# A change to a kernel

A Trainium2 kernel in raw Bass. Each change is traced through the code before it is run; then its result is given, and at the end why.

## The inputs

From the reference program:

~~~python
kernel_name = 'mk_xattn_ffn_d1_seqx_r4_8b2873'
~~~

The reference program's inputs, by name, type and shape:

~~~text
x: float32 [32, 128, 256]
ctx_768: float32 [32, 128, 192]
L0_xattn_Wq: float32 [256, 256]
L0_xattn_bq: float32 [256]
L0_xattn_Wk: float32 [192, 256]
L0_xattn_bk: float32 [256]
L0_xattn_Wv: float32 [192, 256]
L0_xattn_bv: float32 [256]
L0_xattn_Wo: float32 [256, 256]
L0_xattn_bo: float32 [256]
L0_ffn_clip_x: float32 [1]
L0_ffn_clip_down: float32 [1]
L0_ffn_w_gate: float32 [704, 256]
L0_ffn_w_up: float32 [704, 256]
L0_ffn_w_down: float32 [256, 704]
~~~

## The kernel

This version passes the check below. Parts that the changes do not touch are left out, as marked.

~~~python
import math
from contextlib import ExitStack
import concourse.bass as bass
from concourse import mybir
F32 = mybir.dt.float32
BF16 = mybir.dt.bfloat16
I16 = mybir.dt.int16
ALU = mybir.AluOpType
ACT = mybir.ActivationFunctionType
AX = mybir.AxisListType
P = 128
B, S, C = 32, 128, 256
CK = 192
CK2 = CK - P
H, D = 16, 16
I = 704
M6 = 6
LASTM = I - 5 * P
KC = C // P
CLAMP = 10000.0
LOW = 60.0
FLOOR = math.exp(-LOW)
QMAX = 127.0
EPS = 1e-5
ROUND = 12582912.0
G = 4
GT = G * P
NG = B // G
LATE = B - 1
BEGIN, END = -6, B - 1
class Ix:
    def __init__(self, c, i=None, n=B):
        self.c, self.i, self.n = c, i, n
    def __add__(self, k):
        return Ix(self.c + k, self.i, self.n)
    def __sub__(self, k):
        return self + -k
    @property
    def par(self):
        return self.c % 2
    def there(self):
        return self.i is not None or 0 <= self.c < self.n
    def count(self, per=1, more=1):
        k = per * self.c + more
        return k if self.i is None else self.i * (2 * per) + k
    def pair_count(self, per, more=0):
        k = per * (self.c // 2) + more
        return k if self.i is None else self.i * per + k
    def of(self, ap, width=1):
        if self.i is None:
            return ap[:, self.c * width:(self.c + 1) * width]
        return ap[:, bass.ds(self.i * (2 * width) + self.c * width, width)]
    def rows(self, dram, width=1, more=0, n=1):
        k = self.c * width + more
        return dram[k:k + n] if self.i is None else dram[bass.ds(self.i * (2 * width) + k, n)]
def wait(eng, sem, value):
    if not isinstance(value, int) or value > 0:
        eng.wait_ge(sem, value)
def batch_steps(step):
    for b in range(BEGIN, END):
        step(Ix(b))
def xattn_ffn(nc, x, ctxT, Wq, Wk, Wv, Wo, vectors, w_gate, w_up, w_down, consts, out):
    with ExitStack() as stack:
        def sb(name, shape, dt=F32):
            return stack.enter_context(nc.sbuf_tensor(name, shape, dt))
        def pb(name, shape, dt=F32):
            return stack.enter_context(nc.psum_tensor(name, shape, dt))
        def sem(name):
            return stack.enter_context(nc.semaphore(name))
        X = sb("X", [P, B, C])
        consts_sb = sb("consts_sb", [P, P + 4])
        ident = consts_sb[:, 0:P]
        headmask = consts_sb[:, P:P + 4]
        evenodd = sb("evenodd", [P, 2])
        own_rows = sb("own_rows", [P, 2])
        spare_row = sb("spare_row", [P, KC, 2])
        ident_bf = sb("ident_bf", [P, P], BF16)
        ones = sb("ones", [P, P])
        vectors_sb = sb("vectors_sb", [P, 2 + KC + C])
        clip_sb = vectors_sb[:, 0:2]
        bq_sb = vectors_sb[:, 2:2 + KC]
        bo_sb = vectors_sb[:, 2 + KC:].rearrange("p (o c) -> p o c", o=1)
        clip_exp = sb("clip_exp", [P, 2])
        sigq = sb("sigq", [P, 2])
        minus_half = sb("minus_half", [P, 1])
        Z = sb("Z", [P, B, C])
        ZMAX = sb("ZMAX", [P, B])
        down_diag = sb("down_diag", [P, KC, P])
        wdmax = sb("wdmax", [P, KC, 3])
        wgT = sb("wgT", [P, KC, M6 * P], BF16)
        wuT = sb("wuT", [P, KC, M6 * P], BF16)
        wdT = sb("wdT", [P, M6, C], BF16)
        wscale = sb("wscale", [P, 3, M6])
        winv = sb("winv", [P, 3, M6])
        small = sb("small", [P, 16])
        round_sb = sb("round_sb", [P, 2])
        eps_sb = sb("eps_sb", [P, 1])
        wdrow = sb("wdrow", [P, C])
        gate_scale = sb("gate_scale", [P, M6])
        up_scale = sb("up_scale", [P, M6])
        hs = sb("hs", [P, M6])
        HMAX = sb("HMAX", [P, M6, NG])
        HMAXS = sb("HMAXS", [P, M6, NG])
        spread_diag = sb("spread_diag", [P, P])
        ps_s = pb("ps_s", [P, 4, 512])
        ps_g = [pb(f"ps_g{k}", [P, 512]) for k in range(4)]
        BANK_A, BANK_B, BANK_C, BANK_D = ps_g
        ps_o = ps_s[:, 0, :]
        ps_up = (ps_s[:, 1, :], ps_s[:, 2, :], ps_s[:, 3, :])
        ps_gate = (BANK_A, BANK_B)
        ps_t = (BANK_C, BANK_D)
        s = {n: sem(n) for n in (
            "consts_in vectors_in wk_in wq_in wv_in wo_in ctx0_in ctx1_in x0_in x1_in wg_in wu_in wd_in out0_done out1_done "
            "pe_s pe_m pe_st pe_pv pe_k pe_xt pe_v pe_q pe_wo "
            "dve_init dve_max dve_m dve_qa dve_clip dve_o dve_rc dve_at dve_divided dve_x1 dve_st1 dve_st2 dve_mv1 dve_mv2 "
            "dve_zmax dve_small dve_w dve_neg dve_wmax dve_wscale dve_wq dve_part dve_scales dve_xc dve_h dve_hs dve_hmax dve_h16 "
            "dve_hq dve_y dve_xr dve_xqT dve_res "
            "pool_clip act_exp act_neg act_km act_xt act_v act_q act_misc act_w16 act_wT act_xr act_silu act_silu5 "
            "act_up act_h1 act_xqT "
            "pool_init pool_less1 pool_less2 pool_eps1 pool_rs1 pool_ka xh_done pool_bo pool_attn pool_eps2 pool_rs2 z_done "
            "pool_h pool_y pool_xc "
            "pe_small pe_wT pe_xqT pe_gate pe_up pe_shared pe_y").split()}
        with ExitStack() as phase_a:
            def sba(name, shape, dt=F32):
                return phase_a.enter_context(nc.sbuf_tensor(name, shape, dt))
# ... lines 126 to 146 left out
            shifts = sba("shifts", [P, 2 * P + 16])
            vaug = [sba(f"vaug{k}", [P, H, 32]) for k in range(2)]
            mx = sba("mx", [P, 4, 4])
            pT = [sba(f"pT{k}", [P, 4, 512]) for k in range(2)]
            o32 = sba("o32", [P, H, 32])
            rc = sba("rc", [P, H])
            attn = sba("attn", [P, H, D])
            attnT = sba("attnT", [P, KC, P])
            wg_f = sba("wg_f", [P, M6, C])
            wu_f = sba("wu_f", [P, M6, C])
            wg_i = sba("wg_i", [P, M6, C], I16)
            wu_i = sba("wu_i", [P, M6, C], I16)
            wg_q = sba("wg_q", [P, M6, C], BF16)
            wu_q = sba("wu_q", [P, M6, C], BF16)
        Hb = sb("Hb", [P, NG, 5, GT])
        Hb5 = sb("Hb5", [P, NG // 2, GT])
        with ExitStack() as phase_b:
            def sbb(name, shape, dt=F32):
                return phase_b.enter_context(nc.sbuf_tensor(name, shape, dt))
            wd_f = sbb("wd_f", [P, KC, M6 * P])
            wd_i = sbb("wd_i", [P, KC, M6 * P], I16)
            wd_q = sbb("wd_q", [P, KC, M6 * P], BF16)
            xs16 = [sbb(f"xs16{k}", [P, G, C], I16) for k in range(2)]
            xs = [sbb(f"xs{k}", [P, G, C], BF16) for k in range(2)]
            xqT = [sbb(f"xqT{k}", [P, KC, GT], BF16) for k in range(2)]
            upc = [sbb(f"upc{k}", [P, GT]) for k in range(3)]
        h16 = [sb(f"h16{k}", [P, 5, GT], I16) for k in range(2)]
        h165 = sb("h165", [P, GT], I16)
        hq = [sb(f"hq{k}", [P, 5, GT], BF16) for k in range(2)]
        hq5 = sb("hq5", [P, GT], BF16)
        y = [[sb(f"y{k}{h}", [P, 2, C]) for h in range(2)] for k in range(2)]
        TENANTS = {
            "A": [("T0", 0, "act_neg", 4, 1), ("PV", -1, "dve_o", 1, 1)],
            "B": [("T1", 0, "act_neg", 4, 2), ("K", 2, "act_km", 2, 2)],
            "C": [("T2", 0, "act_neg", 4, 3), ("Q", 2, "act_q", 1, 1)],
            "D": [("T3", 0, "act_neg", 4, 4), ("V", 1, "act_v", 1, 1)],
        }
        BANK_M, BANK_XT, BANK_WO, BANK_SPARE = [ps_s[:, k, :] for k in range(4)]
        def head(w, j):
            return 8 * (j // 2) + 2 * w + j % 2
        block = stack.enter_context(nc.Block())
        def gate_or_up_load(eng, w_dram, w_sb, landed):
            eng.dma_start(w_sb[:, 0:5, :], w_dram[0:5 * P, :].rearrange("(m p) c -> p m c", p=P)) \
               .then_inc(s[landed], 16)
            for half in (0, LASTM):
                eng.dma_start(w_sb[half:half + LASTM, 5, :], w_dram[5 * P:I, :]) \
                   .then_inc(s[landed], 16)
        def down_load(eng):
            wd = w_down.rearrange("(k p) i -> p k i", p=P)
            eng.dma_start(wd_f[:, :, 0:I], wd).then_inc(s["wd_in"], 16)
            eng.dma_start(wd_f[:, :, I:I + LASTM], wd[:, :, 5 * P:I]).then_inc(s["wd_in"], 16)
        WEIGHT_CHUNKS = [[(kind, m) for m in ms] for kind in range(3) for ms in ((0, 1, 2, 3), (4, 5))]
        def turned(n):
            bank, emptied, count = ((BANK_XT, "dve_max", B), (BANK_SPARE, "dve_max", B),
                                    (BANK_C[:, :], "dve_neg", 2), (BANK_D[:, :], "dve_neg", 2),
                                    (BANK_M, "dve_o", B - 1), (BANK_SPARE, "act_wT", 2))[n]
            return bank.bitcast(BF16), emptied, count
        early = (LATE - 1) % 2
# ... lines 205 to 208 left out
        MAXIMA = {0: [(0, m) for m in range(6)], 1: [(1, 0), (1, 1)], 2: [(1, 2)], 3: [(1, 3)], 4: [(1, 4)], 5: [(1, 5)]}
        MAXIMA.update({8 + m: [(2, m)] for m in range(6)})
        SCALED = {7: (0, 0), 8: (0, 3), 13: (1, 0), 14: (1, 3), 19: (2, 0), 26: (2, 3)}
        ROUNDED = {9: 0, 15: 1, 27: 2}
        STRIPS = [bank[:, :] for bank in ps_g]
        GP, OWN = ((1, 3), (1, 3, 4)), ((0, 2, 4), (0, 2))
        def gp_count(g):
            return 5 * (g // 2) + (2 if g % 2 else 0)
        def up_read(i):
            g, m = divmod(i, 5)
            if m in GP[g % 2]:
                return "act_up", gp_count(g) + GP[g % 2].index(m) + 1
            return "dve_h", 5 * g - gp_count(g) + OWN[g % 2].index(m) + 1
        def multiplied(g, m):
            if m in GP[g % 2]:
                return "pool_h", gp_count(g) + GP[g % 2].index(m) + 1
            return "dve_h", 5 * g - gp_count(g) + OWN[g % 2].index(m) + 1
        def one(ap):
            return ap.rearrange("p (o t) -> p o t", o=1)
        def hidden(g, m):
            return Hb[:, g, m, :] if m < 5 else Hb5[:, g // 2, :]
        def group(ap, g):
            return ap[:, G * g:G * (g + 1), :]
        def spread_max(eng, nth):
            eng.wait_ge(s["dve_part"], nth)
            eng.matmul(ps_o[:, 256:256 + P], ones[:, :], spread_diag[:, :], start=True, stop=True) \
               .then_inc(s["pe_small"], 1)
        NINIT = 9
        NCONST = 6
        @block.sync
        def _(eng):
            def load_x(b):
                wait(eng, s[f"x{b.par}_in"], (b - 2).pair_count(16, 16))
                eng.dma_start(b.of(X), b.rows(x).rearrange("o t c -> t o c")).then_inc(s[f"x{b.par}_in"], 16)
            def load_wo():
                rows = Wo.rearrange("(c k v e d) n -> c e v d k n", c=2, k=2, v=2, e=2)
                for c in range(2):
                    for e in range(2):
                        for v in range(2):
                            at = 64 * c + 32 * e + 16 * v
                            eng.dma_start(wo[at:at + 16, :, :], rows[c, e, v]).then_inc(s["wo_in"], 16)
            def load_ctx(b):
                wait(eng, s["pe_v"], (b - 2).count())
                src = b.rows(ctxT)
                eng.dma_start(ctx[b.par][:, 0:1, :], src[:, 0:P, :].rearrange("o c t -> c o t")) \
                   .then_inc(s[f"ctx{b.par}_in"], 16)
                eng.dma_start(ctx[b.par][0:CK2, 1:2, :], src[:, P:CK, :].rearrange("o c t -> c o t")) \
                   .then_inc(s[f"ctx{b.par}_in"], 16)
            def step(b):
                if b.i is None and b.c < 0:
                    return
                if (b + 6).there():
                    load_x(b + 6)
                if (b + 2).there():
                    load_ctx(b + 2)
                if b.i is None and b.c == 0:
                    gate_or_up_load(eng, w_up, wu_f, "wu_in")
                if b.i is None and b.c == 1:
                    load_wo()
                if b.i is None and b.c == 2:
                    down_load(eng)
            load_x(Ix(0))
            load_ctx(Ix(0))
            load_x(Ix(1))
            load_ctx(Ix(1))
            for b in (2, 3, 4):
                load_x(Ix(b))
            gate_or_up_load(eng, w_gate, wg_f, "wg_in")
            load_x(Ix(5))
            batch_steps(step)
            for g in range(NG):
                for half in range(2):
                    if (g, half) == (NG - 1, 1):
                        break
                    added = "dve_res" if half or g == NG - 1 else "pool_y"
                    eng.wait_ge(s[added], NG if g == NG - 1 else g + 1)
                    at = G * g + 2 * half
                    eng.dma_start(out[at:at + 2].rearrange("o t c -> t o c"),
                                  y[g % 2][half][:, :, :]).then_inc(s[f"out{g % 2}_done"], 16)
            for t in range(2):
                eng.wait_ge(s["dve_res"], NG + 1 + t)
                eng.dma_start(out[B - 2 + t], y[(NG - 1) % 2][1][:, t, :]).then_inc(s[f"out{(NG - 1) % 2}_done"], 16)
            for par in range(2):
                eng.wait_ge(s[f"out{par}_done"], 32 * (NG // 2) + 16 * par)
        @block.tensor
        def _(eng):
            def keep_busy(bank, stationary, moving, times):
                for _ in range(times):
                    eng.matmul(bank[:, :], stationary, moving, start=True, stop=True)
            eng.wait_ge(s["pool_init"], 2)
            keep_busy(BANK_A, ones[:, :], vaug[0][:, :, :].rearrange("p h d -> p (h d)"), 2)
            keep_busy(BANK_A[:, 0:P], ones[:, :], ones[:, :], 1)
            eng.wait_ge(s["consts_in"], 16)
            eng.wait_ge(s["dve_init"], 2)
            def tenant(b, name, bank):
                chain = TENANTS[bank]
                at, step = [t[0] for t in chain].index(name), b
                while True:
                    at -= 1
                    if at < 0:
# ... lines 309 to 316 left out
            def project_keys(b):
# ... lines 318 to 324 left out
                for c in range(KC):
                    eng.matmul(BANK_B[:, c * P:(c + 1) * P], wk[:, 0, c * P:(c + 1) * P],
                               ctx[n.par][:, 0, :], start=True, stop=False)
                    mm = eng.matmul(BANK_B[:, c * P:(c + 1) * P], wk[0:CK2 + 1, 1, c * P:(c + 1) * P],
                                    ctx[n.par][0:CK2 + 1, 1, :], start=False, stop=True)
                mm.then_inc(s["pe_k"], 1)
            def project_queries(b):
# ... lines 332 to 343 left out
            def project_values(b):
                n = b + 1
                if not n.there():
                    return
                tenant(b, "V", "D")
                if n.i is None and n.c == 0:
                    eng.wait_ge(s["wv_in"], 32)
                eng.matmul(BANK_D[:, 0:C], ctx[n.par][:, 0, :], wv[:, 0, :], start=True, stop=False)
                eng.matmul(BANK_D[:, 0:C], ctx[n.par][0:CK2 + 1, 1, :], wv[0:CK2 + 1, 1, :],
                           start=False, stop=True).then_inc(s["pe_v"], 1)
            def turn_rows(b, bank=BANK_XT):
                n = b + 2
                if not n.there():
                    return
                wait(eng, s["xh_done"], n.count())
                for c in range(KC):
                    mm = eng.transpose(bank[:, c * P:(c + 1) * P], xh[n.par][:, c * P:(c + 1) * P], ident[:, :])
                mm.then_inc(s["pe_xt"], 1)
            def project_out(m, bank=BANK_WO):
                if not m.there():
                    return
                if m.i is None and m.c == 0:
                    eng.wait_ge(s["wo_in"], 128)
                wait(eng, s["dve_at"], m.count())
                for k in range(KC):
                    mm = eng.matmul(bank[:, 0:C], attnT[:, k, :], wo[:, k, :],
                                    start=(k == 0), stop=(k == KC - 1))
                mm.then_inc(s["pe_wo"], 1)
            def scores(b):
# ... lines 373 to 381 left out
                for c in range(KC):
                    for w in range(4):
                        rows = slice(32 * w, 32 * w + 32)
                        mm = eng.matmul(ps_s[:, w, 2 * c * P:2 * (c + 1) * P], qT[b.par][rows, c, :],
                                        km[b.par][rows, c, :, :].rearrange("p e t -> p (e t)"),
                                        start=True, stop=True)
                mm.then_inc(s["pe_s"], 1)
            def turn_shifts(b):
                if not b.there():
                    return
                wait(eng, s["dve_m"], b.count())
                for e in range(2):
                    at = (P + 16) * e
                    mm = eng.transpose(BANK_M[:, e * P:(e + 1) * P], shifts[:, at:at + P], ident[:, :])
                mm.then_inc(s["pe_m"], 1)
# ... lines 397 to 412 left out
            def weigh(b):
                m = b - 1
                if not m.there():
                    return
                tenant(b, "PV", "A")
                wait(eng, s["act_v"], m.count())
                wait(eng, s["pool_clip"], m.count())
                wait(eng, s["dve_clip"], m.count())
                weigh_tiles(m, range(4), BANK_A[:, :]).then_inc(s["pe_pv"], 1)
            def weigh_tiles(m, tiles, bank):
                strips = bank.rearrange("p (k n v t) -> p k v n t", k=2, n=4, v=2)
                for w in tiles:
                    for j in range(4):
                        mm = eng.matmul(strips[32 * j:32 * j + 32, w // 2, w % 2], vaug[m.par][:, head(w, j), :],
                                        pT[m.par][:, w, j * P:(j + 1) * P].rearrange("p (n t) -> p n t", n=4),
                                        start=True, stop=True)
                return mm
            def turn_weights(n):
# ... lines 431 to 440 left out
            def spread_down_scale():
                eng.wait_ge(s["dve_wscale"], 4)
                for k in range(KC):
                    mm = eng.matmul(ps_t[1][:, k * P:(k + 1) * P], ones[:, :], down_diag[:, k, :],
                                    start=True, stop=True)
                mm.then_inc(s["pe_small"], 1)
            def step(b):
# ... lines 448 to 465 left out
            def last_batches():
                b, prev = Ix(LATE), Ix(LATE - 1)
                keep_busy(BANK_B, wg_q[:, 1, 0:P], wg_q[:, 0:2, 0:C], 8)
                turn_shifts(b)
                project_out(b - 3)
                turn_weights(0)
                turn_weights(1)
                shifted_scores(b)
                eng.wait_ge(s["pool_clip"], prev.count())
                eng.wait_ge(s["dve_clip"], prev.count())
                weigh_tiles(prev, range(4), BANK_M).then_inc(s["pe_pv"], 1)
                eng.wait_ge(s["act_wT"], 1)
                project_out(b - 2, BANK_XT)
                turn_weights(2)
                turn_weights(3)
                eng.wait_ge(s["dve_clip"], b.count())
                weigh_tiles(b, (0, 1), BANK_A[:, :]).then_inc(s["pe_pv"], 1)
                eng.wait_ge(s["act_exp"], b.count(2, 2))
                weigh_tiles(b, (2, 3), BANK_B[:, :]).then_inc(s["pe_pv"], 1)
                eng.wait_ge(s["dve_x1"], b.c - 2)
                project_out(b - 1)
                turn_weights(4)
                turn_weights(5)
                eng.wait_ge(s["dve_x1"], b.c - 1)
                for k in range(KC):
                    eng.wait_ge(s["dve_at"], b.count(1, 1 + k))
                    mm = eng.matmul(BANK_XT[:, 0:C], late_attnT[:, k, :], wo[:, k, :],
                                    start=(k == 0), stop=(k == KC - 1))
                mm.then_inc(s["pe_wo"], 1)
            batch_steps(step)
            last_batches()
            def keep_busy_between(bank, w, times):
                keep_busy(bank, w[:, 1, 0:P], w[:, 0:2, 0:C], times)
            keep_busy_between(BANK_A, wg_q, 8)
            eng.wait_ge(s["act_wT"], 5)
            spread_max(eng, 1)
            keep_busy_between(BANK_A, wg_q, 6)
            def turn_x(g, tiles=range(G)):
# ... lines 504 to 513 left out
                for k in range(KC):
                    for t in tiles:
                        mm = eng.transpose(bank[:, k * GT + t * P:k * GT + (t + 1) * P],
                                           xs[g % 2][:, t, k * P:(k + 1) * P], ident_bf[:, :])
                mm.then_inc(s["pe_xqT"], 1)
            def gate_up(g, m):
                i = 5 * g + m
                cols = slice(m * P, m * P + P)
                gate, up = ps_gate[i % 2][:, :], ps_up[i % 3]
                wait(eng, s["act_silu"], i - 1)
# ... lines 524 to 532 left out
            def shared_gate_up(g):
                wait(eng, s["act_silu5"], g // 2)
                wait(eng, s["dve_hs"], g // 2)
                cols = slice(5 * P, I)
                for even_gate in (True, False):
                    for k in range(KC):
                        for half in range(2):
                            rows = slice(LASTM * half, LASTM * half + LASTM)
                            gates = (half == 0) == even_gate
                            mm = eng.matmul(ps_t[0 if gates else 1][rows, :], (wgT if gates else wuT)[:, k, cols],
                                            xqT[half][:, k, :], start=(k == 0), stop=(k == KC - 1))
                mm.then_inc(s["pe_shared"], 1)
            turn_x(0, (0, 1))
            turn_x(0, (2, 3))
            eng.wait_ge(s["act_wT"], 6)
            for g in range(NG):
                if g == 0:
                    eng.wait_ge(s["act_xqT"], 1)
                eng.wait_ge(s["dve_xqT"], g + 1)
                for m in range(5):
                    gate_up(g, m)
                    if m == 0 and g % 2:
                        shared_gate_up(g)
                    if m == 1:
                        turn_x(g + 1)
            eng.wait_ge(s["act_silu5"], NG // 2)
            keep_busy_between(BANK_C, wgT, 10)
            eng.wait_ge(s["dve_hs"], NG // 2)
            spread_down_scale()
            keep_busy_between(BANK_C, wgT, 5)
            spread_max(eng, 2)
            keep_busy_between(BANK_C, wgT, 6)
            for g in range(NG):
                rows = slice(LASTM * (g % 2), LASTM * (g % 2) + LASTM)
                for half in range(2):
                    eng.wait_ge(s["dve_hq"], half + 1 if g == 0 else g + 2)
                    wait(eng, s["dve_y"], 2 * (g - 2) + half + 1)
                    bank = ps_up[1 + half] if g % 2 else ps_gate[half]
                    for t in range(2):
                        tok = slice((2 * half + t) * P, (2 * half + t + 1) * P)
                        to = bank[:, t * C:(t + 1) * C]
                        if (g, half, t) == (NG - 1, 1, 1):
                            eng.wait_ge(s["dve_y"], 2 * NG - 3)
                            to = ps_gate[0][:, 0:C]
                        for m in range(5):
                            eng.matmul(to, hq[g % 2][:, m, tok], wdT[:, m, :], start=(m == 0), stop=False)
                        mm = eng.matmul(to, hq5[rows, tok], wdT[rows, 5, :], start=False, stop=True)
                        if t == 1 or (g, half) == (NG - 1, 1):
                            mm.then_inc(s["pe_y"], 1)
        @block.scalar
        def _(eng):
            for dst, src, landed in ((consts_sb[:, :], consts, "consts_in"),
                                     (wk[:, 0, :], Wk[0:P, :], "wk_in"),
                                     (wk[0:CK2 + 1, 1, :], Wk[P:CK + 1, :], "wk_in"),
                                     (wq[:, :, :], Wq.rearrange("(k p) n -> p k n", p=P), "wq_in"),
                                     (vectors_sb[:, :], vectors, "vectors_in")):
                eng.dma_start(dst, src).then_inc(s[landed], 16)
            eng.wait_ge(s["pool_init"], 3)
            eng.activation(small[:, 9:10], eps_sb[:, :], ACT.Exp)
            eng.dma_start(wv[:, 0, :], Wv[0:P, :]).then_inc(s["wv_in"], 16)
            eng.dma_start(wv[0:CK2 + 1, 1, :], Wv[P:CK + 1, :]).then_inc(s["wv_in"], 16)
            def negative(b, w):
                if b.there():
                    wait(eng, s["pe_st"], b.count())
                    wait(eng, s["pe_pv"], (b - 2).count())
                    eng.activation(pT[b.par][:, w, :], STRIPS[w], ACT.Relu, scale=-1.0).then_inc(s["act_neg"], 1)
            def exps(b, half):
                if b.there():
                    tiles = pT[b.par][:, 2 * half:2 * half + 2, :]
                    wait(eng, s["act_neg"], b.count(4, 2 * half + 2))
                    eng.activation(tiles, tiles, ACT.Exp, scale=-1.0).then_inc(s["act_exp"], 1)
            def halves(bank):
                return bank[:, 0:C].rearrange("p (k t) -> p k t", k=KC)
            def queries(n):
                wait(eng, s["pe_q"], n.count())
                if n.i is None and n.c == 0:
                    eng.wait_ge(s["vectors_in"], 16)
                wait(eng, s["dve_qa"], (n - 2).count())
                for k in range(KC):
                    act = eng.activation(qT[n.par][:, k, :], BANK_C[:, k * P:(k + 1) * P], ACT.Identity,
                                         bias=bq_sb[:, k:k + 1])
                act.then_inc(s["act_q"], 1)
            def values(b):
                wait(eng, s["pe_v"], b.count())
                wait(eng, s["pe_pv"], (b - 2).count())
                if b.i is None and b.c == 0:
                    eng.wait_ge(s["pool_init"], 5)
                eng.copy(vaug[b.par][:, :, 0:D], BANK_D[:, 0:C].rearrange("p (h d) -> p h d", h=H)) \
                   .then_inc(s["act_v"], 1)
            def keys(n):
                wait(eng, s["pe_k"], n.count())
                if n.i is None and n.c == 0:
                    eng.wait_ge(s["dve_init"], NCONST)
                wait(eng, s["pe_s"], (n - 2).count())
                for e in range(2):
                    eng.activation(km[n.par][:, :, e, :], halves(BANK_B), ACT.Copy, scale=evenodd[:, e:e + 1]) \
                       .then_inc(s["act_km"], 1)
            def rows(n, bank=BANK_XT):
                wait(eng, s["pe_xt"], n.count())
                wait(eng, s["pe_q"], (n - 1).count())
                eng.copy(xhT[:, :, :], halves(bank)).then_inc(s["act_xt"], 1)
            def step(b):
                n = b + 2
                if n.there():
                    if n.i is None and n.c == 1:
                        rows(n, BANK_A[:, :])
                    else:
                        rows(n)
                for w in range(4):
                    negative(b, w)
# ... lines 643 to 662 left out
            def copy_weights(n):
                eng.wait_ge(s["pe_wT"], n + 1)
                kind, m = WEIGHT_CHUNKS[n][0]
                chunks = len(WEIGHT_CHUNKS[n])
                src = turned(n)[0][:, 0:chunks * C]
                if kind == 2:
                    dst, src = wdT[:, m:m + chunks, :], src.rearrange("p (m c) -> p m c", m=chunks)
                    eng.copy(dst, src).then_inc(s["act_wT"], 1)
                else:
                    dst = (wgT, wuT)[kind][:, :, m * P:(m + chunks) * P]
                    eng.copy(dst.rearrange("p k (m i) -> p k m i", m=chunks),
                             src.rearrange("p (m k i) -> p k m i", m=chunks, k=KC)).then_inc(s["act_wT"], 1)
            def steps(b):
                step(b)
                if b.i is None and b.c == 2:
                    eng.activation(clip_exp[:, :], clip_sb[:, :], ACT.Exp, scale=-1.0).then_inc(s["act_misc"], 1)
            def last_batches():
                b = Ix(LATE)
                copy_weights(0)
                copy_weights(1)
                negative(b, 0)
                negative(b, 1)
                exps(b, 0)
                eng.wait_ge(s["dve_neg"], 2)
                tiles = pT[b.par][:, 2:4, :]
                eng.activation(tiles, tiles, ACT.Exp).then_inc(s["act_exp"], 1)
                eng.activation(small[:, 8:9], round_sb[:, 0:1], ACT.Silu)
                for piece in range(2, 6):
                    copy_weights(piece)
            batch_steps(steps)
            last_batches()
            def round_x(g):
                if g == 0:
                    eng.activation(xs16[0][:, 0:2, :], Z[:, 0:2, :], ACT.Copy, scale=small[:, 3:4]) \
                       .then_inc(s["act_xr"], 1)
                    eng.wait_ge(s["pe_xqT"], 1)
                    eng.copy(xqT[0][:, :, 0:2 * P], ps_o.bitcast(BF16).rearrange("p (k t) -> p k t", k=KC)[:, :, 0:2 * P]) \
                       .then_inc(s["act_xqT"], 1)
                elif g < NG:
                    if g == 2:
                        eng.wait_ge(s["dve_xc"], 2)
                    wait(eng, s["pool_xc"], g - 2)
                    eng.activation(xs16[g % 2][:, :, :], group(Z, g), ACT.Copy, scale=small[:, 3:4]) \
                       .then_inc(s["act_xr"], 1)
            def silu(g, m):
                i = 5 * g + m
                eng.wait_ge(s["pe_gate"], 5 * g + m + 1)
                eng.activation(hidden(g, m), ps_gate[i % 2][:, :], ACT.Silu, scale=gate_scale[:, m:m + 1]) \
                   .then_inc(s["act_silu"], 1)
                if m in GP[g % 2]:
                    nth = gp_count(g) + GP[g % 2].index(m)
                    k = nth % 3
                    eng.wait_ge(s["pe_up"], 5 * g + m + 1)
                    wait(eng, s["pool_h"], nth - 2)
                    eng.copy(upc[k][:, :], ps_up[i % 3]).then_inc(s["act_up"], 1)
            eng.wait_ge(s["dve_scales"], 1)
            round_x(0)
# ... lines 720 to 727 left out
                       .then_inc(s["act_silu5"], 1)
                silu(g, 1)
                if g % 2 == 0:
                    round_x(g + 2)
                silu(g, 2)
                silu(g, 3)
                silu(g, 4)
            eng.wait_ge(s["dve_scales"], 3)
            for half in range(2):
                tok = slice(half * GT // 2, (half + 1) * GT // 2)
                for m in range(3):
                    act = eng.activation(h16[0][:, m, tok], Hb[:, 0, m, tok], ACT.Copy, scale=hs[:, m:m + 1])
                act.then_inc(s["act_h1"], 1)
            for g in range(1, NG):
                wait(eng, s["dve_hq"], g if g > 1 else 0)
                for m in range(3 if g == 1 else 5):
                    act = eng.activation(h16[g % 2][:, m, :], Hb[:, g, m, :], ACT.Copy, scale=hs[:, m:m + 1])
                if g % 2 == 0:
                    eng.wait_ge(s["dve_hq"], g + 1)
                    act = eng.activation(h165[:, :], hidden(g, 5), ACT.Copy, scale=hs[:, 5:6])
                act.then_inc(s["act_h1"], 1)
        @block.gpsimd
        def _(eng):
            fills = [(ones[:, :], 1.0), (vaug[0][:, :, :], 1.0), (eps_sb[:, :], EPS), (minus_half[:, :], -0.5),
                     (vaug[1][:, :, :], 1.0), (round_sb[:, 0:1], ROUND), (round_sb[:, 1:2], 0.0), (HMAX[:, :, :], 0.0),
                     (shifts[:, :], 0.0)]
            for dst, value in fills:
                eng.memset(dst, value).then_inc(s["pool_init"], 1)
            eng.wait_ge(s["pool_init"], NINIT)
            def spare_keys(n):
                wait(eng, s["act_km"], n.count(2, 2))
                wait(eng, s["pe_st"], (n - 2).count())
                row = spare_row[:, :, :].rearrange("p c (e o) -> p c e o", o=1).broadcast_to([P, KC, 2, S])
                eng.tensor_tensor(ka[n.par][:, :, :, :], km[n.par][:, :, :, :], row, ALU.add).then_inc(s["pool_ka"], 1)
            def clip(b):
                if b.there():
                    tiles = pT[b.par][:, 0:2, :]
                    wait(eng, s["act_exp"], b.count(2, 1))
                    eng.tensor_scalar(tiles, tiles, 2.0, FLOOR, ALU.min, ALU.max).then_inc(s["pool_clip"], 1)
            def step(b):
                n, m = b + 3, b - 4
                if b.c < B:
                    clip(b - 1)
                own_n = n.there() and (n.i is not None or n.c > 0)
                own_m = m.there() and (m.i is not None or m.c < B - 2)
                if n.there():
                    wait(eng, s["dve_mv1"], n.count())
                    eng.tensor_tensor(vareps1[:, :], mv1[n.par][:, 1:2], eps_sb[:, :], ALU.add) \
                       .then_inc(s["pool_eps1"], 1)
                    if own_n:
                        wait(eng, s["xh_done"], (n - 1).count())
                        eng.tensor_tensor(less1[:, :], round_sb[:, 1:2], mv1[n.par][:, 0:1], ALU.subtract) \
                           .then_inc(s["pool_less1"], 1)
                if m.there():
# ... lines 782 to 784 left out
                    if own_m:
                        wait(eng, s["z_done"], (m - 1).count())
                        eng.tensor_tensor(less2[:, :], round_sb[:, 1:2], mv2[m.par][:, 0:1], ALU.subtract) \
                           .then_inc(s["pool_less2"], 1)
                divided = b - 2
# ... lines 790 to 834 left out
            def clip_x(g):
                if g < NG:
                    eng.wait_ge(s["act_xr"], g + 1)
                    wait(eng, s["pe_xqT"], g if g > 1 else 0)
                    eng.tensor_scalar(xs[g % 2][:, :, :], xs16[g % 2][:, :, :], QMAX, -QMAX - 1,
                                      ALU.min, ALU.max).then_inc(s["pool_xc"], 1)
            clip_x(1)
            for g in range(NG):
# ... lines 843 to 855 left out
        def _(eng):
            for k in range(2):
                eng.memset(ctx[k][CK2:CK2 + 1, 1, :], 1.0).then_inc(s["dve_init"], 1)
            def row_max(b):
                if b.there():
                    wait(eng, s["pe_s"], b.count())
                    eng.tensor_reduce(mx[:, :, :], ps_s[:, :, :].rearrange("p w (j t) -> p w j t", j=4),
                                      AX.X, ALU.max).then_inc(s["dve_max"], 1)
            def clamp_max(b):
                if b.there():
                    wait(eng, s["dve_max"], b.count())
                    wait(eng, s["pe_m"], (b - 1).count())
                    if b.i is None and b.c == 0:
                        eng.wait_ge(s["pool_init"], NINIT)
                    to = shifts[:, 16:].rearrange("p (e w r) -> p w r e", e=2, w=4)[:, :, 0:KC, :]
                    eng.tensor_scalar(to, mx[:, :, :].rearrange("p w (c e) -> p w c e", c=KC), CLAMP, LOW - CLAMP,
                                      ALU.min, ALU.max).then_inc(s["dve_m"], 1)
            def shifted_rows(b):
                if b.there():
# ... lines 875 to 879 left out
                    for e in range(2):
                        shift = BANK_M[:, e * P:(e + 1) * P].rearrange("p (o t) -> p o t", o=1).broadcast_to([P, KC, P])
                        rows = eng.scalar_tensor_tensor(out=qa[:, :, e, :], in0=qT[b.par][:, :, :],
                                                        scalar=own_rows[:, e:e + 1], in1=shift,
                                                        op0=ALU.mult, op1=ALU.add)
                    rows.then_inc(s["dve_qa"], 1)
            def clip(b, half):
                if b.there():
                    wait(eng, s["act_exp"], b.count(2, half + 1))
                    tiles = pT[b.par][:, 2 * half:2 * half + 2, :]
                    eng.tensor_scalar(tiles, tiles, FLOOR, None, ALU.max).then_inc(s["dve_clip"], 1)
            def clips(b):
                clip(b, 1)
            def chained(name):
                done = [0]
                def then(instruction):
                    done[0] += 1
                    instruction.then_inc(s[name], 1)
                    eng.wait_ge(s[name], done[0])
                return then
# ... lines 900 to 926 left out
            def turn_heads(m, bank=BANK_A[:, :]):
                if not m.there():
                    return
                wait(eng, s["pe_pv"], m.count())
                wait(eng, s["pool_attn"], (m - 1).count())
                eng.transpose(o32[:, :, :].rearrange("p h r -> p (h r)"), bank).then_inc(s["dve_o"], 1)
                wait(eng, s["dve_o"], m.count())
                eng.reciprocal(rc[:, :], o32[:, :, D]).then_inc(s["dve_rc"], 1)
            def turn_back(m):
                if not m.there():
                    return
                wait(eng, s["pool_attn"], m.count())
                wait(eng, s["pe_wo"], (m - 1).count())
                eng.transpose(attnT[:, :, :].rearrange("p k t -> p (k t)"),
                              attn[:, :, :].rearrange("p h d -> p (h d)")).then_inc(s["dve_at"], 1)
            def normalise(to, rows, mv, rstd, finished):
                eng.tensor_scalar(to, rows, mv[:, 0:1], rstd[:, 0:1], ALU.subtract, ALU.mult) \
                   .then_inc(s[finished], 1)
            def step(b):
# ... lines 946 to 989 left out
                if (b - 5).there():
                    wait(eng, s["z_done"], (b - 5).count())
                    eng.tensor_reduce((b - 5).of(ZMAX), (b - 5).of(Z), AX.X, ALU.max,
                                      apply_absolute_value=True).then_inc(s["dve_zmax"], 1)
                if m.there():
                    eng.bn_stats(stats2[:, :].rearrange("p (o c) -> p o c", o=1), m.of(X)).then_inc(s["dve_st2"], 1)
                if n.there():
                    eng.bn_stats(stats1[:, :].rearrange("p (o c) -> p o c", o=1), n.of(X)).then_inc(s["dve_st1"], 1)
            def whole_weights(n):
                eng.wait_ge(s["act_w16"], n + 1)
                src, dst = ((wg_i, wg_q), (wu_i, wu_q), (wd_i, wd_q))[n]
                eng.tensor_copy(dst[:, :, :], src[:, :, :]).then_inc(s["dve_wq"], 1)
            def steps(b):
# ... lines 1003 to 1008 left out
                if b.i is None and b.c == 3:
                    eng.tensor_copy(ident_bf[:, :], ident[:, :]).then_inc(s["dve_init"], 1)
                    eng.wait_ge(s["act_misc"], 1)
                    small_step(eng.tensor_scalar(clip_exp[:, :], clip_exp[:, :], 1.0, None, ALU.add))
                    small_step(eng.reciprocal(sigq[:, :], clip_exp[:, :]))
                    small_step(eng.tensor_scalar(sigq[:, :], sigq[:, :], 1.0 / QMAX, None, ALU.mult))
            def residual(m, bank):
                wait(eng, s["pe_wo"], m.count())
                wait(eng, s["pool_bo"], m.count())
                xb = m.of(X)
                eng.tensor_tensor(xb, bank[:, 0:C].rearrange("p (o c) -> p o c", o=1), xb, ALU.add) \
                   .then_inc(s["dve_x1"], 1)
            def statistics(m):
                eng.wait_ge(s["dve_x1"], m.count())
                eng.wait_ge(s["dve_mv2"], (m - 1).count())
                eng.bn_stats(stats2[:, :].rearrange("p (o c) -> p o c", o=1), m.of(X)).then_inc(s["dve_st2"], 1)
            def moments(m):
                eng.wait_ge(s["dve_st2"], m.count())
                eng.wait_ge(s["z_done"], min(m.c - 1, B - 2))
                eng.wait_ge(s["pool_eps2"], m.c - 1)
                eng.bn_aggr(mv2[m.par][:, :], stats2[:, :]).then_inc(s["dve_mv2"], 1)
            def largest_z(m, n=1):
                eng.tensor_reduce(ZMAX[:, m.c:m.c + n], Z[:, m.c:m.c + n, :], AX.X, ALU.max,
                                  apply_absolute_value=True).then_inc(s["dve_zmax"], 1)
            def last_batches():
                b = Ix(LATE)
                row_max(b)
                clamp_max(b)
                moments(b - 4)
                turn_heads(b - 2)
                shifted_rows(b)
                residual(b - 3, BANK_WO)
                clips(b - 1)
                statistics(b - 3)
                eng.wait_ge(s["pe_st"], b.count())
                for w in (2, 3):
                    eng.tensor_scalar(pT[b.par][:, w, :], STRIPS[w], 0.0, -LOW, ALU.min, ALU.max) \
                       .then_inc(s["dve_neg"], 1)
                turn_back(b - 2)
                moments(b - 3)
                turn_heads(b - 1, BANK_M)
                clip(b, 0)
                residual(b - 2, BANK_XT)
                statistics(b - 2)
                turn_back(b - 1)
                for half in range(2):
                    heads, cols = slice(8 * half, 8 * half + 8), slice(C * half, C * half + C)
                    k = slice(half, half + 1)
                    eng.wait_ge(s["pe_pv"], b.count(1, 1 + half))
                    eng.transpose(late_o[:, heads, :].rearrange("p h r -> p (h r)"), (BANK_A, BANK_B)[half][:, cols]) \
                       .then_inc(s["dve_o"], 1)
                    eng.wait_ge(s["dve_o"], b.count(1, 1 + half))
                    eng.reciprocal(late_rc[:, heads], late_o[:, heads, D]).then_inc(s["dve_rc"], 1)
                    eng.wait_ge(s["dve_rc"], b.count(1, 1 + half))
                    inv = late_rc[:, heads].rearrange("p (h o) -> p h o", o=1).broadcast_to([P, 8, D])
                    eng.tensor_tensor(late_attn[:, heads, :], late_o[:, heads, 0:D], inv, ALU.mult) \
                       .then_inc(s["dve_divided"], 1)
                    eng.wait_ge(s["dve_divided"], 1 + half)
                    eng.transpose(late_attnT[:, k, :].rearrange("p k t -> p (k t)"),
                                  late_attn[:, heads, :].rearrange("p h d -> p (h d)")).then_inc(s["dve_at"], 1)
                moments(b - 2)
                residual(b - 1, BANK_WO)
                statistics(b - 1)
                residual(b, BANK_XT)
                moments(b - 1)
                statistics(b)
                eng.wait_ge(s["z_done"], LATE - 3)
                largest_z(b - 5, 2)
                moments(b)
                eng.wait_ge(s["z_done"], LATE - 1)
                largest_z(b - 3, 2)
                for m, rstd in ((b - 1, rstd2), (b, rstd1)):
                    eng.wait_ge(s["pool_rs2"], m.count())
                    normalise(Z[:, m.c, :], X[:, m.c, :], mv2[m.par], rstd, "z_done")
                eng.wait_ge(s["z_done"], B)
                largest_z(b - 1, 2)
            batch_steps(steps)
            last_batches()
            eng.wait_ge(s["dve_zmax"], B - 3)
            small_step(eng.tensor_reduce(small[:, 0:1], ZMAX[:, :], AX.X, ALU.max))
            eng.tensor_scalar(spread_diag[:, :], ident[:, :], small[:, 0:1], None, ALU.mult).then_inc(s["dve_part"], 1)
            eng.wait_ge(s["pe_small"], 1)
            small_step(eng.tensor_reduce(small[:, 1:2], ps_o[:, 256:256 + P], AX.X, ALU.max))
            small_step(eng.tensor_scalar(small[:, 2:3], small[:, 1:2], sigq[:, 0:1], None, ALU.mult))
            eng.reciprocal(small[:, 3:4], small[:, 2:3]).then_inc(s["dve_scales"], 1)
            def clip_first_x():
                eng.wait_ge(s["dve_scales"], 1)
                eng.tensor_scalar(xs16[0][:, 2:4, :], Z[:, 2:4, :], small[:, 3:4], None, ALU.mult) \
                   .then_inc(s["dve_xr"], 1)
                for half in range(2):
                    bs = slice(2 * half, 2 * half + 2)
                    eng.wait_ge(s[("act_xr", "dve_xr")[half]], 1)
                    eng.tensor_scalar(xs[0][:, bs, :], xs16[0][:, bs, :], QMAX, -QMAX - 1,
                                      ALU.min, ALU.max).then_inc(s["dve_xc"], 1)
            def copy_xT(g):
                if g == 0:
# ... lines 1105 to 1113 left out
            def largest(g, m, n=1):
                if g < 0:
                    return
                if m < 5:
                    for chunk in range(m, m + n):
                        done, count = multiplied(g, chunk)
                        eng.wait_ge(s[done], count)
                    to = HMAX[:, m:m + n, g]
                else:
                    eng.wait_ge(s["dve_hs"], g // 2 + 1)
                    to = HMAX[:, 5, g:g + 1]
                eng.tensor_reduce(to, Hb[:, g, m:m + n, :] if n > 1 else hidden(g, m), AX.X, ALU.max,
                                  apply_absolute_value=True) \
                   .then_inc(s["dve_hmax"], 1)
            def product(g, m):
                i = 5 * g + m
                eng.wait_ge(s["act_silu"], i + 1)
                eng.wait_ge(s["pe_up"], 5 * g + m + 1)
                eng.tensor_tensor(hidden(g, m), ps_up[i % 3], hidden(g, m), ALU.mult).then_inc(s["dve_h"], 1)
            def shared_product(g):
                if g % 2:
                    eng.wait_ge(s["act_silu5"], g // 2 + 1)
                    eng.wait_ge(s["pe_shared"], g // 2 + 1)
                    eng.tensor_tensor(hidden(g, 5), ps_t[1][:, :], hidden(g, 5), ALU.mult).then_inc(s["dve_hs"], 1)
# ... lines 1138 to 1154 left out
                    product(g, 4)
                else:
                    largest(g, 0, 3)
                    largest(g, 5)
            g = NG - 1
            product(g, 0)
            largest(g - 1, 3, 2)
            shared_product(g)
            product(g, 2)
            largest(g, 0, 3)
            largest(g, 5)
            largest(g, 3)
            largest(g, 4)
            eng.wait_ge(s["dve_hmax"], 2 * NG + 2 * (NG // 2))
            wide = up_scale[:, :].rearrange("p (m o) -> p m o", o=1).broadcast_to([P, M6, NG])
            small_step(eng.tensor_tensor(HMAXS[:, :, :], HMAX[:, :, :], wide, ALU.mult))
            small_step(eng.tensor_reduce(small[:, 0:1], HMAXS[:, :, :].rearrange("p m g -> p (m g)"), AX.X, ALU.max))
            eng.tensor_scalar(spread_diag[:, :], ident[:, :], small[:, 0:1], None, ALU.mult).then_inc(s["dve_part"], 1)
            eng.wait_ge(s["pe_small"], 3)
            small_step(eng.tensor_reduce(small[:, 1:2], ps_o[:, 256:256 + P], AX.X, ALU.max))
            small_step(eng.tensor_scalar(small[:, 4:5], small[:, 1:2], sigq[:, 1:2], None, ALU.mult))
            small_step(eng.reciprocal(small[:, 5:6], small[:, 4:5]))
            eng.tensor_scalar(hs[:, :], up_scale[:, :], small[:, 5:6], None, ALU.mult).then_inc(s["dve_scales"], 1)
            def clip_h(g, tok):
                rows = slice(LASTM * (g % 2), LASTM * (g % 2) + LASTM)
                eng.tensor_scalar(hq5[rows, tok], h165[rows, tok], QMAX, -QMAX - 1, ALU.min, ALU.max)
                eng.tensor_scalar(hq[g % 2][:, :, tok], h16[g % 2][:, :, tok], QMAX, -QMAX - 1, ALU.min, ALU.max) \
                   .then_inc(s["dve_hq"], 1)
            def first_group(half):
                tok = slice(half * GT // 2, (half + 1) * GT // 2)
                for m in (3, 4, 5):
                    to = h16[0][:, m, tok] if m < 5 else h165[:, tok]
                    eng.tensor_scalar(to, hidden(0, m)[:, tok], hs[:, m:m + 1], None, ALU.mult) \
                       .then_inc(s["dve_h16"], 1)
                eng.wait_ge(s["act_h1"], half + 1)
                eng.wait_ge(s["dve_h16"], 3 * half + 3)
                clip_h(0, tok)
            def scale_y(g, half):
                row = one(wdrow[:, :]).broadcast_to([P, 2, C])
                bank = ps_up[1 + half] if g % 2 else ps_gate[half][:, :]
                eng.wait_ge(s["pe_y"], 2 * g + half + 1)
                wait(eng, s[f"out{g % 2}_done"], 32 * (g // 2))
                eng.tensor_tensor(y[g % 2][half][:, :, :], bank.rearrange("p (b c) -> p b c", b=2), row, ALU.mult) \
                   .then_inc(s["dve_y"], 1)
            eng.wait_ge(s["dve_scales"], 3)
            for half in range(2):
                first_group(half)
            for m in (3, 4):
                eng.tensor_scalar(h16[1][:, m, :], hidden(1, m), hs[:, m:m + 1], None, ALU.mult).then_inc(s["dve_h16"], 1)
            for g in range(NG):
                if g + 1 < NG:
                    eng.wait_ge(s["act_h1"], g + 3)
                    wait(eng, s["pe_y"], 2 * g)
                    if g == 0:
                        eng.wait_ge(s["dve_h16"], 8)
                    clip_h(g + 1, slice(0, GT))
                if g == 0:
                    small_step(eng.tensor_scalar(wdrow[:, :], ps_t[1][:, 0:C], small[:, 4:5], None, ALU.mult))
# ... lines 1213 to 1228 left out
def kernel(x, ctx_768, L0_xattn_Wq, L0_xattn_bq, L0_xattn_Wk, L0_xattn_bk, L0_xattn_Wv, L0_xattn_bv,
# ... lines 1230 to 1236 left out
    for p in range(P):
        consts[p, P + p // D % 4] = D ** -0.5
    def padded(*rows):
        stacked = np.concatenate(rows)
        return np.concatenate([stacked, np.zeros((2 * P - len(stacked), C), stacked.dtype)])
    arrays = {
# ... lines 1243 to 1255 left out
    }
    nc = bacc.Bacc("TRN2", target_bir_lowering=False, num_devices=1)
    aps = [nc.dram_tensor(f"in_{n}", a.shape, mybir.dt.from_np(a.dtype), kind="ExternalInput").ap()
           for n, a in arrays.items()]
    aps.append(nc.dram_tensor("out", (B, S, C), F32, kind="ExternalOutput").ap())
# ... lines 1261 to 1264 left out
~~~

## The check

Each version is built for the chip and then run in the instruction-level simulator with its race detector on. The run must end, and the outputs must be finite and agree with the reference within bounds. A version can fail by a data race, a semaphore race, a deadlock, NaN or inf, wrong values, a read of memory that it has not written, or a refusal by the build. The simulator fills memory that was never written with NaN and refuses most reads of bytes that still belong to an earlier tile.

## Change 1, to the kernel above

~~~diff
--- before.py
+++ after.py
@@ -173,7 +173,8 @@
         h16 = [sb(f"h16{k}", [P, 5, GT], I16) for k in range(2)]
         h165 = sb("h165", [P, GT], I16)
         hq = [sb(f"hq{k}", [P, 5, GT], BF16) for k in range(2)]
-        hq5 = sb("hq5", [P, GT], BF16)
+        hq5 = [sb(f"hq5{k}", [P, GT], BF16) for k in range(2)]
+        wd5 = sb("wd5", [P, 2, C], BF16)
         y = [[sb(f"y{k}{h}", [P, 2, C]) for h in range(2)] for k in range(2)]
         TENANTS = {
             "A": [("T0", 0, "act_neg", 4, 1), ("PV", -1, "dve_o", 1, 1)],
@@ -233,7 +234,7 @@
             eng.wait_ge(s["dve_part"], nth)
             eng.matmul(ps_o[:, 256:256 + P], ones[:, :], spread_diag[:, :], start=True, stop=True) \
                .then_inc(s["pe_small"], 1)
-        NINIT = 9
+        NINIT = 10
         NCONST = 6
         @block.sync
         def _(eng):
@@ -562,8 +563,8 @@
             keep_busy_between(BANK_C, wgT, 5)
             spread_max(eng, 2)
             keep_busy_between(BANK_C, wgT, 6)
+            eng.wait_ge(s["act_misc"], 2)
             for g in range(NG):
-                rows = slice(LASTM * (g % 2), LASTM * (g % 2) + LASTM)
                 for half in range(2):
                     eng.wait_ge(s["dve_hq"], half + 1 if g == 0 else g + 2)
                     wait(eng, s["dve_y"], 2 * (g - 2) + half + 1)
@@ -576,7 +577,7 @@
                             to = ps_gate[0][:, 0:C]
                         for m in range(5):
                             eng.matmul(to, hq[g % 2][:, m, tok], wdT[:, m, :], start=(m == 0), stop=False)
-                        mm = eng.matmul(to, hq5[rows, tok], wdT[rows, 5, :], start=False, stop=True)
+                        mm = eng.matmul(to, hq5[g // 2 % 2][:, tok], wd5[:, g % 2, :], start=False, stop=True)
                         if t == 1 or (g, half) == (NG - 1, 1):
                             mm.then_inc(s["pe_y"], 1)
         @block.scalar
@@ -689,6 +690,10 @@
                 eng.activation(small[:, 8:9], round_sb[:, 0:1], ACT.Silu)
                 for piece in range(2, 6):
                     copy_weights(piece)
+                eng.wait_ge(s["act_wT"], 6)
+                eng.wait_ge(s["pool_init"], NINIT)
+                eng.copy(wd5[0:LASTM, 0, :], wdT[0:LASTM, 5, :])
+                eng.copy(wd5[LASTM:, 1, :], wdT[LASTM:, 5, :]).then_inc(s["act_misc"], 1)
             batch_steps(steps)
             last_batches()
             def round_x(g):
@@ -749,7 +754,7 @@
         @block.gpsimd
         def _(eng):
             fills = [(ones[:, :], 1.0), (vaug[0][:, :, :], 1.0), (eps_sb[:, :], EPS), (minus_half[:, :], -0.5),
-                     (vaug[1][:, :, :], 1.0), (round_sb[:, 0:1], ROUND), (round_sb[:, 1:2], 0.0), (HMAX[:, :, :], 0.0),
+                     (vaug[1][:, :, :], 1.0), (round_sb[:, 0:1], ROUND), (round_sb[:, 1:2], 0.0), (HMAX[:, :, :], 0.0), (wd5[:, :, :], 0.0),
                      (shifts[:, :], 0.0)]
             for dst, value in fills:
                 eng.memset(dst, value).then_inc(s["pool_init"], 1)
@@ -1176,8 +1181,8 @@
             small_step(eng.reciprocal(small[:, 5:6], small[:, 4:5]))
             eng.tensor_scalar(hs[:, :], up_scale[:, :], small[:, 5:6], None, ALU.mult).then_inc(s["dve_scales"], 1)
             def clip_h(g, tok):
-                rows = slice(LASTM * (g % 2), LASTM * (g % 2) + LASTM)
-                eng.tensor_scalar(hq5[rows, tok], h165[rows, tok], QMAX, -QMAX - 1, ALU.min, ALU.max)
+                if g % 2 == 0:
+                    eng.tensor_scalar(hq5[g // 2 % 2][:, tok], h165[:, tok], QMAX, -QMAX - 1, ALU.min, ALU.max)
                 eng.tensor_scalar(hq[g % 2][:, :, tok], h16[g % 2][:, :, tok], QMAX, -QMAX - 1, ALU.min, ALU.max) \
                    .then_inc(s["dve_hq"], 1)
             def first_group(half):
~~~

### Trace

1. The diff, hunk by hunk.
   - Allocations: `hq5` goes from one `[P, GT]` BF16 tensor to a list of two. `wd5`, `[P, 2, C]` BF16, is new and sits between `hq5` and `y`.
   - `NINIT` goes from 9 to 10.
   - PE: a wait `act_misc >= 2` comes before the output loop, and `rows` goes away.
   - PE: the closing matmul reads `hq5[g // 2 % 2][:, tok]` and `wd5[:, g % 2, :]` over 128 partitions.
   - ACT: at the end of `last_batches`, waits on `act_wT` 6 and `NINIT`, then two copies from `wdT[.., 5, :]` into `wd5`. The second increments `act_misc`.
   - Pool: a memset of `wd5` to 0.0, ninth in `fills`.
   - DVE: `clip_h` writes all of `hq5[g // 2 % 2]`, for even g only.

2. Counts on `pool_init`. The fills are now ten: ones 1, vaug0 2, eps 3, minus_half 4, vaug1 5, ROUND 6, zero 7, HMAX 8, wd5 9, shifts 10. The printed waits for 2, 3 and 5 keep their meaning. `clamp_max` waits on `NINIT` = 10, which includes shifts. This agrees.

3. Is `act_misc` 2 only met by the new copy? The printed increments are the `clip_exp` activation at b = 2 (value 1) and the second `wd5` copy (value 2). Both are on ACT. The DVE wait for 1 is met by the first. The ScalarE queue is strict FIFO, so the second copy's completion stands for the first as well. Parts of the scalar `step` are left out; no other increment is visible.

4. Is the algebra right? LASTM = 704 - 640 = 64. `shared_gate_up` puts the even group in rows 0:64 and the odd group in rows 64:128 of `Hb5[:, g // 2, :]`. `down_load` puts the columns 640:704 also at 704:768, so `wdT[:, 5, :]` holds the same 64 rows twice. `wd5[:, 0, :]` would be rows 0:64 and zeros, and `wd5[:, 1, :]` zeros and rows 64:128. A 128-row contraction with finite `hq5` gives only the wanted half. Starts at partitions 0 and 64, BF16, SBUF to SBUF on ACT: legal. Matmul shapes are 128 x 128 stationary and 128 x 256 moving, output 256 fp32, within a bank.

5. The `hq5` slots by hand.
   - g = 0: both halves write `hq5[0]`, `dve_hq` 1 and 2, and PE waits for `half + 1`. The `hq` instruction behind it on the strict FIFO Vector queue carries the increment.
   - g = 1: no `hq5` write. PE waits `dve_hq >= 3` and reads slot 0.
   - g = 2: `clip_h(2)` writes slot 1 after `pe_y >= 2`, while group 1 may still read slot 0. The slots differ.
   - g = 4: slot 0 again, after `pe_y >= 6`. Groups 0 to 2 are complete, and slot 0 was last read by groups 0 and 1.
   - g = 6: slot 1, after `pe_y >= 10`. Groups 2 and 3 are complete.
   - g = 7: reads slot 1.
   
   For `h165`, ACT at g = 2 waits `dve_hq >= 3`, after both reads for g = 0. At g = 4 it waits for 5, after `clip_h(2)` at 4. No clash appears.

6. Which bytes does `wd5` own, and who else writes them? `h16`, `h165`, `hq`, `hq5`, `wd5` and `y` are taken with `sb` after `phase_b` has closed, so they may reuse its bytes. Must they? The persistent tensors up to `spread_diag` add up, per partition, to X and Z 65536; consts, evenodd, own_rows and spare_row 560; ident_bf and ones 768; vectors, clip_exp, sigq and minus_half 1060; ZMAX, down_diag and wdmax 1176; wgT, wuT and wdT 9216; wscale and winv 144; small, round and eps 76; wdrow 1024; gate_scale, up_scale and hs 72; HMAX and HMAXS 384; spread_diag 512. That is 80528. Hb adds 81920 and Hb5 8192: 170640. `phase_b` adds 30720: 201360. The late set is 10240 + 1024 + 10240 + 2048 + 1024 + 8192 = 32768. Stacked on top it would need 234128, above the roughly 208 KiB (212992) that the Trainium skill (SBUF — State Buffer) gives as usable. With reuse the top is 203408, which fits. So the late set starts where `phase_b` started.

7. Offsets from that common base.
   - `phase_b`: wd_f 0 to 6144, wd_i to 9216, wd_q to 12288, xs16 to 16384, xs to 20480, xqT0 to 22528, xqT1 22528 to 24576, upc to 30720.
   - Late set: h16 0 to 10240, h165 to 11264, hq to 21504, hq5[0] to 22528, hq5[1] to 23552, wd5 23552 to 24576, y 24576 to 32768.
   
   `wd5` is exactly `xqT[1][:, 1, :]`. Every size here is a multiple of 1024, so padding does not move them apart.

8. When are the two alive? `wd5` is zeroed at the start and filled in ACT's `last_batches`, before `round_x(0)`. The quantised activations of odd groups then go to `xqT[1]`: PE runs `turn_x(g + 1)` in each group and waits `dve_xqT >= g + 1`, and `shared_gate_up` reads `xqT[half][:, k, :]` with half = 1, k = 1. The body of `copy_xT` is partly left out, but those printed reads require `xqT[1][:, 1, :]` to be written for groups 1, 3, 5 and 7. Each such write replaces `wd5`. Nothing refills `wd5` afterwards; its only ACT copies are in `last_batches`.

9. Is that overwrite a race instead? ACT issues `round_x(1)` after the `wd5` copies, and its `act_xr` increment reaches 2 on a later instruction of the same FIFO. Pool's `clip_x(1)` waits `act_xr >= 2`, and the turning of group 1 needs its result; the exact wait in `turn_x` is not printed. The later PE read of `wd5` comes after `dve_xqT` 8 and after the whole gate phase. So the visible chain orders copy, overwrite and read, which makes the stale value deterministic rather than racing.

10. What does PE read? For g = 0 the moving operand `wd5[:, 0, :]` is tokens 0:256 of group 7's quantised activations for k = 1, and `wd5[:, 1, :]` is tokens 256:512. These are finite BF16 integers within -128 to 127, on all 128 partitions, with no zero half. The sixth chunk of every output therefore adds unrelated products, from the other group's hidden rows too. The size is like that of genuine quantised weights, so the error is large beside the 704-term sum.

11. The other moved neighbours. `hq5[1]` lies over `xqT[1][:, 0, :]` and is written only at `clip_h(2)` and `clip_h(6)`, after the gate phase. `y` now lies over `upc` and 2048 bytes beyond; it is written after `pe_y`, later than the maxima, which waited for the `pool_h` products. These are late writes only. The early write of `wd5` is the odd one out.

12. Weighing. Semaphore counts, slots and operand forms hold. The certain fault is the life of `wd5`, filled before `xqT[1]` uses the same bytes and read after. The forecast is finite outputs that differ from the reference. Less likely, the detector reports the aliasing first through an edge in the unprinted lines.

Verdict before the run: it gives wrong values (chance of passing: 4 in 100).

### Result

The version read memory that it had not written, or went out of bounds.

~~~text
RuntimeError: Attempt to read data for sbuf tensor wd5 (id: 101) accessed memory that's potentially conflicting with
  - xqT1 (line 165, 
~~~

## Trying a fix

Steps 6 to 8 found it: `wd5` shares bytes with `xqT1`, the tensor the message, cut after "line 165", names as conflicting. The repair must give `wd5` its own bytes from memset to last matmul; allocation beside `spread_diag`, before both phases, avoids phase A too.

~~~diff
--- before.py
+++ after.py
@@ -103,4 +103,5 @@
         HMAXS = sb("HMAXS", [P, M6, NG])
         spread_diag = sb("spread_diag", [P, P])
+        wd5 = sb("wd5", [P, 2, C], BF16)
         ps_s = pb("ps_s", [P, 4, 512])
         ps_g = [pb(f"ps_g{k}", [P, 512]) for k in range(4)]
@@ -175,5 +176,4 @@
         hq = [sb(f"hq{k}", [P, 5, GT], BF16) for k in range(2)]
         hq5 = [sb(f"hq5{k}", [P, GT], BF16) for k in range(2)]
-        wd5 = sb("wd5", [P, 2, C], BF16)
         y = [[sb(f"y{k}{h}", [P, 2, C]) for h in range(2)] for k in range(2)]
         TENANTS = {
~~~

No later tensor overlays `wd5`, so its zeros and halves survive until the output matmuls. By step 6's sizes the top stays at 203408 bytes; phase A and phase B move up together by 1024. `hq5[1]` and `y` still reuse phase B bytes, but are written after the gate phase. What remains is a hidden `act_misc` increment or an ordering fault in left-out lines, which looks unlikely. Chance of passing: 88 in 100.

The patched version passed the check.

The run bears out that `wd5`, filled this early, needs bytes that no other tensor writes before its last read; on a chip the patched version was not run. The patch cures the fault, adds no ordering and keeps the whole change. It gives up only the reuse of phase B's space by `wd5`, and the computed top stays at 203408. Any slot among the persistent tensors ahead of `phase_a` holds the same lifetime. The place chosen for `wd5` rests on no left-out line. The computed top holds only if phase A, whose allocations are partly left out, ends below it.

## Why change 1 failed

The deciding rule is in the check's text: most reads are refused when their bytes still belong to an earlier tile, and no exception is made there for ordered accesses. Before the change the closing matmul read `wdT`, allocated ahead of both phases, and the late tensors were first written after the gate phase.

A chip would be harmed too: by the order in the code, the matmul would multiply by activations. This is not run.

The trace in hindsight. Step 12 went wrong: "The forecast is finite outputs that differ from the reference." It assumed that the simulator lets the matmul read the foreign bytes and that only the comparison at the end objects. The refusal comes before any output exists. Step 10's values are what a chip would use, not what the simulator reaches.

Step 12 also put the chance of an aliasing report on "an edge in the unprinted lines". No missing edge is needed. Step 9's ordered chain speaks against a race there, but leaves ownership of the bytes untouched.

Step 11 rightly sets `hq5[1]` and `y` apart: both are written late and read after that. The patched version still lets them reuse phase B's bytes, and it passes.

To carry over. When a new buffer is added among allocations that reuse a closed phase's space, compare its first write with the last use, read or write, of the old tenant of the same bytes. If the old tenant is written between the fill and the read, with no refill, this simulator refuses most such reads before any values are compared. If the fill comes before a read that the old tenant still needs, the old tenant's data are lost instead.
